# A change to a kernel

A Trainium2 kernel in raw Bass. Each change is traced through the code before it is run; then its result is given, and at the end why.

## The inputs

From the reference program:

~~~python
kernel_name = 'mk_conv_preact_d1_conv_nchw256_r4_c3fd2f'
_drawn_inputs = setup_inputs
def setup_inputs(seed: int=0):
    np.random.seed(seed)
    _w = jnp.asarray
    def _rec_inputs():
        import jax
        import jax.numpy as jnp
        _gk = jax.random.key(seed)
        x = -0.0001732 + 1 * jax.random.normal(jax.random.fold_in(_gk, 1), (8, 64, 48, 48), jnp.float32)
        return x
    x = _rec_inputs()
    def _L0_conv_setup():
        import jax, jax.numpy as jnp
        import numpy as np
        B, IN_C, OUT_C, K, S, H, W = (8, 64, 64, 3, 8, 48, 48)
        key = jax.random.key(seed)
        k1, k2, k3, k4, k5 = jax.random.split(key, 5)
        fan_in = IN_C * K * K
        return {'x': jax.random.normal(k1, (B, IN_C, H, W), jnp.float32), 'coupler_w': jax.random.normal(k2, (S, IN_C, 1, 1), jnp.float32) * 0.05, 'coupler_b': jax.random.normal(k3, (S,), jnp.float32) * 0.05, 'weight': jax.random.normal(k4, (OUT_C, IN_C, S, K, K), jnp.float32) * (1.0 / np.sqrt(fan_in)), 'bias': jax.random.normal(k5, (OUT_C,), jnp.float32) * 0.05}
    _L0_conv_all = _L0_conv_setup()
    _L0_conv_in = {k: v for k, v in _L0_conv_all.items() if k in ('coupler_w', 'coupler_b', 'weight', 'bias')}
    del _L0_conv_all
    return {'x': x, 'L0_conv_coupler_w': _L0_conv_in['coupler_w'], 'L0_conv_coupler_b': _L0_conv_in['coupler_b'], 'L0_conv_weight': _L0_conv_in['weight'], 'L0_conv_bias': _L0_conv_in['bias']}
def setup_inputs(seed=0):
    import zlib
    import numpy as np
    out = dict(_drawn_inputs(seed))
    spreads = {}
    factors = {'L0_conv_coupler_b': 3.982}
    for name, (base, spread) in spreads.items():
        noise = np.random.default_rng([zlib.crc32(name.encode()), seed]).standard_normal(out[name].shape)
        drawn = base * np.exp(spread * noise) if base else spread * noise
        out[name] = jnp.asarray(drawn.astype(out[name].dtype))
    for name, factor in factors.items():
        out[name] = (out[name] * factor).astype(out[name].dtype)
    return out
~~~

## The kernel

This version passes the check below. Parts that the changes do not touch are left out, as marked.

~~~python
from contextlib import ExitStack
from concourse import mybir
F32 = mybir.dt.float32
F16 = mybir.dt.float16
I32 = mybir.dt.int32
ALU = mybir.AluOpType
ACT = mybir.ActivationFunctionType
AX = mybir.AxisListType
P = 128
IMAGES, C, H, W = 8, 64, 48, 48
SETS, K = 8, 3
HW = H * W
ROUNDS = IMAGES // 2
PW = W // 2
PAIRS = H * PW
TPI = PAIRS // P
TILES = 2 * TPI
PADDED = (H + 2) * PW
N = SETS * C
POINTS = (1, 2, 0, 3)
NP = len(POINTS)
CHUNK = 384
CHUNKS = HW // CHUNK
LOADS = 3
EPS = 1e-5
X_SCALE = 512.0
W_TOP = 2.0 ** 14
TINY = 2.0 ** -100
W_TAILS_OF_POINT = ((3, 3), (5, 5), (7, 8), (9, 10))
FIRST_ROWS = 24
FIRST_PAIRS = FIRST_ROWS * PW
FIRST_TILES = 4
PIX = 2 * TILES
LOOK = 2
SETS_OF_BANKS = 3
WARM_SMALL = (28, 30)
WARM_WIDE = 10
W_STEPS = 8
PREP_CHAIN = 16
F_PARTS = 4
BIAS_TILES = 3
BIAS_PARTS = TPI // BIAS_TILES
TAIL_PARTS = 2
POINTS_AT = (5, 6, 7, 8)
HEADS_AT = (9, 10, 12, 13)
TAILS_TILE = (8, 9, 11, 12)
EDGES_AT = 11
LOAD_AT = 14
def program(nc, x, x_pix, weight, bias, coupler_w, coupler_b, matrices, out):
    with ExitStack() as ctx:
        def sb(name, shape, dt=F32):
            return ctx.enter_context(nc.sbuf_tensor(name, shape, dt))
        def sem(name):
            return ctx.enter_context(nc.semaphore(name))
        w_raw = sb("w_raw", [P, K, K, N])
        w_sum = sb("w_sum", [P, K, N])
        w_pts = sb("w_pts", [P, 2, K, N])
        w_head = sb("w_head", [P, NP, K, N], F16)
        w_tail = sb("w_tail", [P, NP, 2, N], F16)
        w_max_part = sb("w_max_part", [P, K])
        w_max = sb("w_max", [P, 2])
        tiny = sb("tiny", [P, 2])
        magnitude = sb("magnitude", [P, 2])
        inverse = sb("inverse", [P, 2])
        scale = sb("scale", [P, 2])
        half_scale = sb("half_scale", [P, 2])
        minus_half_scale = sb("minus_half_scale", [P, 2])
        undo = sb("undo", [P, 2])
        ones = sb("ones", [P, P])
        ones_exp = sb("ones_exp", [1, 1])
        cw_pair = sb("cw_pair", [P, 2, SETS])
        cw_pts = sb("cw_pts", [P, 2, 3, 2 * SETS], F16)
        cb_all = sb("cb_all", [P, SETS])
        bias_all = sb("bias_all", [P, C])
        mats = sb("mats", [P, 2, P])
        mean_mat, diff_mat = (mats[:, k, :] for k in range(2))
        minus_half = sb("minus_half", [P, 1])
        x_raw = sb("x_raw", [P, HW])
        stats = sb("stats", [P, CHUNKS, 6])
        mean_var = sb("mean_var", [P, 2])
        group = sb("group", [P, 3])
        mean = group[:, 0:1]
# ... lines 83 to 87 left out
        norm_scale = sb("norm_scale", [P, 1])
        v_pts = sb("v_pts", [P, NP, PAIRS])
        v_head = sb("v_head", [P, NP, PADDED], F16)
# ... lines 91 to 98 left out
        op_two = [sb(f"op_two{b}", [P, 2, PADDED], F16) for b in range(2)]
# ... lines 100 to 107 left out
        last_mixed = sb("last_mixed", [P, 2, C])
        bias_part = sb("bias_part", [P, BIAS_TILES * 2, C])
        y_out = [sb(f"y_out{b}", [P, TPI, 2, C]) for b in range(2)]
        pair = [ctx.enter_context(nc.psum_tensor(f"pair{s}", [P, 2, N], F32)) for s in range(SETS_OF_BANKS)]
        side = ctx.enter_context(nc.psum_tensor("side", [P, N], F32))
        w_bank = ctx.enter_context(nc.psum_tensor("w_bank", [P, N], F32))
        logit_ps = side[:, 0:PIX * SETS]
        group_ps = side[:, PIX * SETS:PIX * SETS + 3]
        mats_loaded = sem("mats_loaded")
        small_loaded = sem("small_loaded")
        w_loaded = [sem(f"w_loaded{r}") for r in range(K)]
        ready = sem("ready")
        cleared = sem("cleared")
        w_bounds = sem("w_bounds")
        w_chain = sem("w_chain")
        w_added = sem("w_added")
        w_sums = sem("w_sums")
        w_point1 = sem("w_point1")
        w_point2 = sem("w_point2")
        w_heads = [sem(f"w_heads{k}") for k in range(NP)]
        w_tails = sem("w_tails")
        w_minus = sem("w_minus")
        c_heads = sem("c_heads")
# ... lines 131 to 139 left out
        v_first = [sem(f"v_first{k}") for k in range(NP)]
        v_scaled = sem("v_scaled")
        edge_done = sem("edge_done")
        h_done = sem("h_done")
        t_done = sem("t_done")
        h_first = sem("h_first")
        t_first = sem("t_first")
        late_scaled = sem("late_scaled")
        first_in = [sem(f"first_in{g}") for g in range(2)]
# ... lines 149 to 176 left out
        def spread(ap, n):
            return ap.unsqueeze(2).to_broadcast([P, ap.shape[1], n])
        def point_operands(k, rows=slice(0, H)):
# ... lines 180 to 185 left out
        def x_part(m, k):
            cols = slice(k * (HW // LOADS), (k + 1) * (HW // LOADS))
            return x_raw[:, cols], x_pair[m, :, cols]
        block = ctx.enter_context(nc.Block())
        @block.sync
        def _(sp):
            def wait(signal, value):
                sp.wait_ge(signal, value)
                sp.nop(nofuse=True)
            def fill_ops(b, g, m):
                lo, pts = C * b, slice(2 * g, 2 * g + 2)
                heads = v_head[lo:lo + C, pts, :]
                wait(h_done, m * NP + 2 * g + 2)
                sp.dma_start(op[b][0:C, :, pts, :], heads.unsqueeze(1).to_broadcast([C, 2, 2, PADDED])) \
                    .then_inc(ops_in[b][g], 16)
                sp.dma_start(op[b][C:P, 1, pts, 0:PAIRS], heads[:, :, PW:PW + PAIRS]).then_inc(ops_in[b][g], 16)
                if g == 0:
                    sp.dma_start(op_two[b][C:P, :, :], v_head[lo:lo + C, 1, :].unsqueeze(1).to_broadcast([C, 2, PADDED])) \
                        .then_inc(ops_in[b][g], 16)
                else:
                    sp.dma_start(op_two[b][0:C, :, :], heads).then_inc(ops_in[b][g], 16)
                wait(t_done, m * NP + 2 * g + 2)
                sp.dma_start(op[b][C:P, 0, pts, :], v_tail[lo:lo + C, pts, :]).then_inc(ops_in[b][g], 16)
            def first_fill(g, part):
                pts = slice(2 * g, 2 * g + 2)
# ... lines 211 to 213 left out
                width = cols.stop - cols.start
                below = slice(0, FIRST_PAIRS) if part == 0 else slice(FIRST_PAIRS, PAIRS)
                above = slice(below.start + PW, below.stop + PW)
                heads = v_head[0:C, pts, :]
                wait(heads_made, 2 * g + 2)
                sp.dma_start(op[0][0:C, 0, pts, cols], heads[:, :, cols]).then_inc(landed, 16)
                sp.dma_start(op[0][0:C, 1, pts, cols], heads[:, :, cols]).then_inc(fifth, 16)
                sp.dma_start(op[0][C:P, 1, pts, below], heads[:, :, above]).then_inc(landed, 16)
                if g == 0:
                    sp.dma_start(op_two[0][C:P, :, cols], v_head[0:C, 1, cols].unsqueeze(1).to_broadcast([C, 2, width])) \
                        .then_inc(landed, 16)
                else:
                    sp.dma_start(op_two[0][0:C, :, cols], heads[:, :, cols]).then_inc(landed, 16)
                wait(tails_made, 2 * g + 2)
                sp.dma_start(op[0][C:P, 0, pts, cols], v_tail[0:C, pts, cols]).then_inc(landed, 16)
            def load_res(b, n):
                sp.dma_start(x_res[b].rearrange("p t a c -> p t (a c)"), x_pix_v[n, b, :, :, :]).then_inc(xres_in[b], 16)
            def last_store():
                sp.dma_start(out_v[ROUNDS - 1, 1, :, TPI - 1, :],
                             y_out[1][:, TPI - 1, :, :].rearrange("p a c -> p (a c)")).then_inc(stored[1], 16)
            def store(b, n, t0, t1):
                wait(out_done, n * TILES + b * TPI + t1 + 1)
                sp.dma_start(out_v[n, b, :, t0:t1, :],
                             y_out[b][:, t0:t1, :, :].rearrange("p t a c -> p t (a c)")).then_inc(stored[b], 16)
            for k in range(LOADS):
                sp.dma_start(*x_part(0, k)).then_inc(x_loaded[k], 16)
            sp.dma_start(mats[:, :, :], matrices).then_inc(mats_loaded, 16)
            for r in range(K):
                sp.dma_start(w_raw[:, r, :, :].rearrange("p b n -> p (b n)"), weight[:, r, :]).then_inc(w_loaded[r], 16)
            first_fill(0, 0)
            first_fill(1, 0)
# ... lines 245 to 247 left out
            def round_(n, more):
                wait(half_done, n * TILES + SETS_OF_BANKS)
                wait(out_done, n * TILES + 1)
                load_res(1, n)
                fill_ops(1, 0, n)
                fill_ops(1, 1, n)
                store(0, n, 0, TPI)
                if more:
                    load_res(0, n + 1)
                    wait(half_done, n * TILES + TPI + SETS_OF_BANKS)
                    fill_ops(0, 0, n + 1)
                    fill_ops(0, 1, n + 1)
                    store(1, n, 0, TPI)
                else:
                    store(1, n, 0, TPI - 2)
                    store(1, n, TPI - 2, TPI - 1)
                    for a in range(2):
                        wait(last_steps[a], 5)
                    last_store()
# ... lines 267 to 272 left out
        def _(pe):
            def group_sums(m):
                if not isinstance(m, int) or m:
                    pe.wait_ge(prep, m * PREP_CHAIN)
                pe.wait_ge(prep, m * PREP_CHAIN + 2)
                nc.tensor.matmul(group_ps[:, 0:2], mean_mat[:, :], mean_var[:, :], start=True, stop=True)
                nc.tensor.matmul(group_ps[:, 2:3], diff_mat[:, :], mean_var[:, 0:1], start=True, stop=True) \
                    .then_inc(group_done, 1)
            def logits(m):
                pe.wait_ge(h_done, m * NP + 2)
                pe.wait_ge(t_done, m * NP + 2)
                lg = logit_ps.rearrange("p (b t a s) -> p t a b s", b=2, t=TPI, a=2)
                for t in range(TPI):
                    at = slice(PW + t * P, PW + (t + 1) * P)
                    parts = [(v, k, c) for k in range(2) for v, c in ((v_head, 0), (v_head, 1), (v_tail, 0))]
                    for n, (v, k, c) in enumerate(parts):
                        last = nc.tensor.matmul(lg[:, t, :, :, :], v[:, k, at], cw_pts[:, c, 1 - k:3 - k, :],
                                                start=n == 0, stop=n == len(parts) - 1)
                last.then_inc(logit_done, 1)
# ... lines 292 to 310 left out
            def first_point(i, a, n, first=False):
                b, t = i // TPI, i % TPI
                pe.wait_ge(half_done, n * TILES + i + 1)
                point(b, a, t, pair[i % SETS_OF_BANKS][:, a, :], True, first).then_inc((m1_done, m2_done)[a], 1)
            def first_points(i, n, filled=False):
                if i % TPI == 0 or filled:
                    pe.wait_ge(ops_in[i // TPI][0], (n + 1) * 16 * F_PARTS)
                if filled:
                    pe.wait_ge(rest_in[0], 16)
                for a in range(2):
                    first_point(i, a, n)
            def last_points(i, n, begin=False):
# ... lines 323 to 325 left out
                elif t == 0 or (begin and i == FIRST_TILES):
                    pe.wait_ge(ops_in[b][1], (n + 1) * 16 * F_PARTS)
                if begin and i == FIRST_TILES:
                    pe.wait_ge(rest_in[1], 16)
                for a in range(2):
                    pe.wait_ge(seeded, n * 2 * TILES + 2 * i + a + 1 + 2 * LOOK)
                    point(b, 2 + a, t, pair[s][:, a, :], False, begin and i == 0).then_inc(y_done, 1)
            def round_(n, more, begin=False):
                for i in range(TILES):
                    last_points(i, n, begin)
                    if 0 < i < TILES - 2:
                        first_points(i + 2, n, begin and i + 2 == FIRST_TILES)
                    elif i >= TILES - 2 and more:
                        first_points(i + 2 - TILES, n + 1)
                    if more and i == 4:
                        group_sums(n + 1)
                    if more and i == 11:
                        logits(n + 1)
                if more:
                    first_points(2, n + 1)
            def warm_small(count):
                for k in range(count):
                    nc.tensor.matmul(w_bank[:, 2 * P:3 * P], ones[:, :], ones[:, :], start=True, stop=True)
            pe.wait_ge(ready, 1)
            warm_small(WARM_SMALL[0])
            pe.wait_ge(mats_loaded, 16)
            group_sums(0)
            warm_small(WARM_SMALL[1])
            pe.wait_ge(bounds_set, 2)
            pe.wait_ge(w_chain, 2)
            nc.tensor.matmul(w_bank[:, 0:2], ones[:, :], tiny[:, :], start=True, stop=False)
            nc.tensor.matmul(w_bank[:, 0:2], ones[:, :], w_max[:, :], start=False, stop=True).then_inc(w_added, 1)
            pe.wait_ge(h_first, 1)
            pe.wait_ge(w_chain, 3)
            for k in range(WARM_WIDE):
                nc.tensor.matmul(w_bank[:, :], v_head[:, 1, PW:PW + P], v_head[:, 1, PW:PW + N], start=True, stop=True)
            pe.wait_ge(first_in[0], 16 * (F_PARTS + 1))
            for i in range(2):
                first_point(i, 0, 0, i == 0)
            pe.wait_ge(c_tails, 1)
            pe.wait_ge(h_done, 1)
            pe.wait_ge(h_first, 2)
            pe.wait_ge(t_first, 2)
            logits(0)
            for i in range(2):
                first_point(i, 1, 0, i == 0)
            first_points(2, 0)
            round_(0, True, True)
            with pe.Fori(1, ROUNDS - 1) as n:
                round_(n, True)
            round_(ROUNDS - 1, False)
        @block.scalar
        def _(act):
            def edge(m, k):
                v_rows = v_pts[:, k, :].rearrange("p (h w) -> p h w", w=PW)
                x_rows = x_raw[:, :].rearrange("p (h w a) -> p h w a", w=PW, a=2)
                col, a = ((0, 1), (PW - 1, 0))[k - 2]
                act.activation(v_rows[:, :, col:col + 1], x_rows[:, :, col:col + 1, a], ACT.Identity,
                               bias=mean[:, 0:1], scale=-1.0).then_inc(edge_done, 1)
            def edges(m):
                act.wait_ge(scale_ready, m + 1)
                act.wait_ge(t_done, m * NP)
                for k in range(2, NP):
                    edge(m, k)
            def scaled_point(m, k):
                act.wait_ge(scale_ready, m + 1)
                act.wait_ge(v_done, (m - 1) * NP + k + 1)
                if k >= 2:
                    act.wait_ge(edge_done, m * 2 + k - 1)
                act.activation(v_pts[:, k, :], v_pts[:, k, :], ACT.Identity, bias=shift[:, 0:1] if k == 0 else 0.0,
                               scale=norm_scale[:, 0:1]).then_inc(v_scaled, 1)
            def input_heads(m, k):
                act.wait_ge(v_scaled, (m - 1) * NP + k + 1)
# ... lines 399 to 404 left out
            def first_heads(k, part):
                act.wait_ge(scale_ready, 1)
                act.wait_ge(v_first[k], ((1, 2), (2, 3), (2, 3), (2, 3))[k][part])
                if k >= 2 and part == 0:
                    edge(0, k)
                    act.wait_ge(edge_done, k - 1)
                lo, hi = ((0, FIRST_PAIRS), (FIRST_PAIRS, PAIRS))[part]
                act.activation(v_head[:, k, PW + lo:PW + hi], v_pts[:, k, lo:hi], ACT.Copy, scale=norm_scale[:, 0:1]) \
                    .then_inc((h_first, h_done)[part], 1)
            def exponentials(m):
                act.wait_ge(prep, m * PREP_CHAIN + 9)
                act.activation(mix[:, :, :], logit[:, :, :], ACT.Exp).then_inc(exp_done, 1)
            def load_ahead(m):
                act.wait_ge(edge_done, m * 2)
                if isinstance(m, int) and m == 1:
                    for k in range(NP):
                        act.wait_ge(v_first[k], 2 if k == 0 else LOADS)
                else:
                    act.wait_ge(v_done, (m - 1) * NP)
                act.dma_start(x_raw[:, :], x_pair[m, :, :]).then_inc(x_ahead, 16)
            def copy_m1(i, n):
                act.wait_ge(m1_done, n * TILES + i + 1)
                act.wait_ge(seeded, n * 2 * TILES + 2 * i + 2)
                act.activation(m1_sb[:, i % LOOK, :], pair[i % SETS_OF_BANKS][:, 0, :], ACT.Copy).then_inc(m1_copied, 1)
            def round_(n, more, ahead, copied=0):
                for i in range(TILES):
                    if i >= copied:
                        copy_m1(i, n)
                    if more and i == EDGES_AT:
                        edges(n + 1)
                    if more and i in HEADS_AT:
                        scaled_point(n + 1, HEADS_AT.index(i))
                        input_heads(n + 1, HEADS_AT.index(i))
                    if ahead and i == LOAD_AT:
                        load_ahead(n + 2)
                    if more and i == 15:
                        exponentials(n + 1)
            def w_heads_of(k, rows=slice(0, K)):
                if k < 2:
                    act.wait_ge((w_point1, w_point2)[k], (rows.stop, 1)[k])
                src = w_pts[:, k, rows, :] if k < 2 else w_raw[:, rows, 2 * (k - 2), :]
                act.activation(w_head[:, k, rows, :], src, ACT.Copy,
                               scale=half_scale[:, 0:1] if k < 2 else scale[:, 0:1]).then_inc(w_heads[k], 1)
            def bound_of(r):
                act.wait_ge(w_loaded[r], 16)
                if r:
                    act.wait_ge(w_bounds, r)
                act.activation(w_pts[0:C, 1, :, :], w_raw[0:C, r, :, :], ACT.Abs, accum_out=w_max_part[0:C, r:r + 1]) \
                    .then_inc(w_bounds, 1)
            act.dma_start(bias_all[:, :], bias.partition_broadcast(P)).then_inc(small_loaded, 16)
            act.dma_start(cb_all[:, :], coupler_b.partition_broadcast(P)).then_inc(small_loaded, 16)
            act.wait_ge(cleared, 1)
            for b in range(2):
                act.dma_start(cw_pair[C * b:C * b + C, b, :], coupler_w).then_inc(small_loaded, 16)
            act.wait_ge(ready, 1)
            act.activation(ones_exp[:, :], ones[0:1, 0:1], ACT.Exp)
            bound_of(0)
            first_heads(1, 0)
            bound_of(1)
            bound_of(2)
            first_heads(0, 0)
            act.wait_ge(w_chain, W_STEPS)
            w_heads_of(0, slice(0, 1))
            w_heads_of(0, slice(1, 2))
            w_heads_of(0, slice(2, 3))
            first_heads(1, 1)
            first_heads(0, 1)
            first_heads(2, 0)
            w_heads_of(1)
            first_heads(3, 0)
            w_heads_of(2)
            copy_m1(0, 0)
            w_heads_of(3)
            act.wait_ge(w_tails, 6)
            act.activation(w_tail[C:P, 3, 1, :], w_tail[C:P, 2, 1, :], ACT.Copy, scale=-1.0).then_inc(w_minus, 1)
            exponentials(0)
            copy_m1(1, 0)
# ... lines 482 to 488 left out
        def _(dve):
            def statistics(chunks):
                for k in chunks:
                    last = dve.bn_stats(stats[:, k, :], x_raw[:, k * CHUNK:(k + 1) * CHUNK])
                    if k == CHUNKS - 1:
                        last.then_inc(prep, 1)
            def aggregate(m):
                dve.wait_ge(prep, m * PREP_CHAIN + 1)
                dve.nop(nofuse=True)
                dve.bn_aggr(mean_var[:, :], stats[:, :, :]).then_inc(prep, 1)
# ... lines 499 to 506 left out
            def scale_and_shift(m):
                dve.wait_ge(rstd_done, m + 1)
                dve.wait_ge(h_done, m * NP)
                norm = dve.tensor_scalar(norm_scale[:, :], rstd[:, :], X_SCALE, None, ALU.mult)
                if isinstance(m, int) and m == 0:
                    norm.then_inc(scale_ready, 1)
                    return
                norm.then_inc(prep, 1)
                dve.wait_ge(prep, m * PREP_CHAIN + 6)
                dve.scalar_tensor_tensor(shift[:, :], mean[:, :], -2.0, norm_scale[:, :], ALU.mult, ALU.mult) \
                    .then_inc(scale_ready, 1)
            def with_bias(m):
                dve.wait_ge(logit_done, m + 1)
                dve.scalar_tensor_tensor(logit[:, :, :], logit_ps.rearrange("p (q s) -> p q s", s=SETS), undo[:, 1:2],
                                         cb_all[:, :].unsqueeze(1).to_broadcast([P, PIX, SETS]), ALU.mult, ALU.add) \
                    .then_inc(prep, 1)
            def maximum(m):
                dve.wait_ge(prep, m * PREP_CHAIN + 7)
                dve.tensor_reduce(top[:, :], logit[:, :, :], axis=AX.X, op=ALU.max).then_inc(prep, 1)
            def less_maximum(m):
                dve.wait_ge(prep, m * PREP_CHAIN + 8)
                dve.tensor_tensor(logit[:, :, :], logit[:, :, :], spread(top[:, :], SETS), ALU.subtract).then_inc(prep, 1)
            def add_up(m):
                dve.wait_ge(exp_done, m + 1)
                dve.tensor_reduce(total[:, :], mix[:, :, :], axis=AX.X, op=ALU.add).then_inc(prep, 1)
            def invert(m):
                dve.wait_ge(prep, m * PREP_CHAIN + 10)
                dve.reciprocal(total[:, :], total[:, :]).then_inc(prep, 1)
            def divide(m):
                dve.wait_ge(prep, m * PREP_CHAIN + 11)
                dve.tensor_tensor(logit[:, :, :], mix[:, :, :], spread(total[:, :], SETS), ALU.mult).then_inc(prep, 1)
            def add_up_again(m):
                dve.wait_ge(prep, m * PREP_CHAIN + 12)
                dve.tensor_reduce(top[:, :], logit[:, :, :], axis=AX.X, op=ALU.add).then_inc(prep, 1)
            def invert_again(m):
                dve.wait_ge(prep, m * PREP_CHAIN + 13)
                dve.reciprocal(top[:, :], top[:, :]).then_inc(prep, 1)
            def divide_again(m):
                dve.wait_ge(prep, m * PREP_CHAIN + 14)
                dve.tensor_tensor(mix[:, :, :], logit[:, :, :], spread(top[:, :], SETS), ALU.mult).then_inc(prep, 1)
            def selection(m, dst, signal):
                dve.wait_ge(prep, m * PREP_CHAIN + 15)
                dve.tensor_reduce(dst[1], mix[:, :, :], axis=AX.X, op=ALU.add).then_inc(prep, 1)
                dve.tensor_scalar(dst[0], mix[:, :, :], undo[:, 0:1], None, ALU.mult).then_inc(signal, 1)
            def seed(i, n, pixels=(0, 1)):
                plus, minus = (pair[i % SETS_OF_BANKS][:, a, :] for a in range(2))
                m1 = m1_sb[:, i % LOOK, :]
                if 0 in pixels:
                    dve.wait_ge(m2_done, n * TILES + i + 1)
                    dve.wait_ge(m1_copied, n * TILES + i + 1)
                    dve.tensor_tensor(plus, minus, m1, ALU.add).then_inc(seeded, 1)
                if 1 in pixels:
                    dve.tensor_tensor(minus, m1, minus, ALU.subtract).then_inc(seeded, 1)
            def sets_of(i, lo):
                return pair[i % SETS_OF_BANKS][:, :, lo * C:(lo + SETS // 2) * C].rearrange("p a (s c) -> p a s c", c=C)
            def weights_of(i, lo):
                return sel_w[:, 2 * i:2 * i + 2, lo:lo + SETS // 2].unsqueeze(3).to_broadcast([P, 2, SETS // 2, C])
# ... lines 564 to 583 left out
                def product(a):
                    dve.wait_ge(y_done, n * 2 * TILES + 2 * i + a + 1)
                    dve.tensor_tensor(last_prod[:, a, :, :],
                                      pair[i % SETS_OF_BANKS][:, a, :].rearrange("p (s c) -> p s c", c=C),
                                      spread(sel_w[:, 2 * i + a, :], C), ALU.mult).then_inc(last_steps[a], 1)
                def to_four(a):
                    dve.wait_ge(last_steps[a], 1)
                    dve.tensor_tensor(hf[:, a, :, :], last_prod[:, a, 0:SETS // 2, :],
                                      last_prod[:, a, SETS // 2:SETS, :], ALU.add).then_inc(last_steps[a], 1)
                def to_two(a):
                    dve.wait_ge(last_steps[a], 2)
                    dve.tensor_tensor(last_quarter[:, a, :, :], hf[:, a, 0:2, :], hf[:, a, 2:4, :], ALU.add) \
                        .then_inc(last_steps[a], 1)
                def to_one(a):
                    dve.wait_ge(last_steps[a], 3)
                    dve.tensor_tensor(last_mixed[:, a, :], last_quarter[:, a, 0, :], last_quarter[:, a, 1, :], ALU.add) \
                        .then_inc(last_steps[a], 1)
                def result(a):
                    dve.wait_ge(last_steps[a], 4)
                    dve.tensor_tensor(y_out[b][:, t, a, :], last_mixed[:, a, :], x_res[b][:, t, a, :], ALU.add) \
                        .then_inc(last_steps[a], 1)
# ... lines 605 to 614 left out
            def take_selection(n):
                dve.wait_ge(sel_done, n)
                dve.wait_ge(half_done, n * TILES + SETS_OF_BANKS)
                dve.wait_ge(bias_done, n * 2 * BIAS_PARTS)
                dve.tensor_copy(sel_now[:, :], sel_next[:, :]).then_inc(sel_copied, 1)
            def round_(n, more):
                for i in range(TILES):
                    if i == 0:
                        dve.wait_ge(sel_copied, n + 1)
                    if i + 1 < TILES or more:
                        multiply(i, n)
                        halve(i, n)
                    else:
                        last_tile(n)
                    if more and i == 1:
                        dve.wait_ge(x_ahead, (n + 1) * 16)
                        statistics(range(CHUNKS // 2))
                    if more and i == 2:
                        statistics(range(CHUNKS // 2, CHUNKS))
                    if more and i == 3:
                        aggregate(n + 1)
                    if more and i == 5:
                        group_variance(n + 1)
                    if more and i == 6:
                        scale_and_shift(n + 1)
                    if more and i == 12:
                        with_bias(n + 1)
                        maximum(n + 1)
                    if more and i == 13:
                        less_maximum(n + 1)
                    if more and i == 14:
                        add_up(n + 1)
                    if more and i == 14:
                        invert(n + 1)
                        divide(n + 1)
                    if more and i == 15:
                        add_up_again(n + 1)
                        invert_again(n + 1)
                    if more and i == 16:
                        divide_again(n + 1)
                        selection(n + 1, sel_next_parts, sel_done)
                    if i + 2 < TILES:
                        seed(i + 2, n)
                    elif more:
                        seed(i + 2 - TILES, n + 1)
                if more:
                    take_selection(n + 1)
            dve.memset(diff_sq[:, :], 0.0).then_inc(seeded, 2 * LOOK)
            dve.memset(var_eps[:, :], 0.0).then_inc(half_done, SETS_OF_BANKS)
            def first_point_tails():
                for r, lo, hi, slot in ((0, 0, C, 0), (1, C, P, 0), (2, 0, P, 1)):
                    dve.wait_ge(w_heads[0], r + 1)
                    dve.scalar_tensor_tensor(w_tail[lo:hi, 0, slot, :], w_pts[lo:hi, 0, r, :], half_scale[lo:hi, 0:1],
                                             w_head[lo:hi, 0, r, :], ALU.mult, ALU.subtract).then_inc(w_tails, 1)
            def second_point_tails():
                dve.wait_ge(w_heads[1], 1)
                for r, lo, hi, k, slot in ((0, 0, C, 1, 0), (1, C, P, 1, 0), (2, C, P, 2, 1)):
                    dve.scalar_tensor_tensor(w_tail[lo:hi, k, slot, :], w_pts[lo:hi, 1, r, :], half_scale[lo:hi, 0:1],
                                             w_head[lo:hi, 1, r, :], ALU.mult, ALU.subtract).then_inc(w_tails, 1)
            def kernel_sum(r):
                dve.wait_ge(w_loaded[r], 16)
                dve.tensor_tensor(w_sum[:, r, :], w_raw[:, r, 0, :], w_raw[:, r, 2, :], ALU.add).then_inc(w_sums, 1)
            def kernel_point1(r):
                dve.wait_ge(w_sums, r + 1)
                dve.tensor_tensor(w_pts[:, 0, r, :], w_sum[:, r, :], w_raw[:, r, 1, :], ALU.add).then_inc(w_point1, 1)
            def kernel_point2():
                dve.wait_ge(w_sums, K)
                dve.wait_ge(w_bounds, K)
                dve.tensor_tensor(w_pts[:, 1, :, :], w_sum[:, :, :], w_raw[:, :, 1, :], ALU.subtract).then_inc(w_point2, 1)
            def last_point_tails(k, part):
                dve.wait_ge(w_heads[k], 1)
                src = w_raw[:, :, 2 * (k - 2), :]
                if part == 0:
                    dve.scalar_tensor_tensor(w_tail[0:C, k, :, :], src[0:C, 0:K:2, :], scale[0:C, 0:1],
                                             w_head[0:C, k, 0:K:2, :], ALU.mult, ALU.subtract).then_inc(w_tails, 1)
                else:
                    dve.scalar_tensor_tensor(w_tail[C:P, k, 0, :], src[C:P, 1, :], scale[C:P, 0:1],
                                             w_head[C:P, k, 1, :], ALU.mult, ALU.subtract).then_inc(w_tails, 1)
            def coupler_parts():
                cw = cw_pair[:, :, :].rearrange("p b s -> p (b s)")
                cw_two = cw.unsqueeze(1).to_broadcast([P, 2, 2 * SETS])
                dve.wait_ge(w_chain, W_STEPS)
                dve.tensor_scalar(cw_pts[:, 0, 1:3, :], cw_two, half_scale[:, 1:2], None, ALU.mult)
                dve.tensor_scalar(cw_pts[:, 0, 0, :], cw, minus_half_scale[:, 1:2], None, ALU.mult).then_inc(c_heads, 1)
                dve.wait_ge(c_heads, 1)
                dve.scalar_tensor_tensor(cw_pts[:, 1, 1:3, :], cw_two, half_scale[:, 1:2], cw_pts[:, 0, 1:3, :],
                                         ALU.mult, ALU.subtract)
                dve.scalar_tensor_tensor(cw_pts[:, 1, 0, :], cw, minus_half_scale[:, 1:2], cw_pts[:, 0, 0, :],
                                         ALU.mult, ALU.subtract).then_inc(c_tails, 1)
            def first_input_point(part):
                rows = (slice(0, FIRST_ROWS), slice(FIRST_ROWS, H))[part]
                v_out, even, odd = point_operands(0, rows)
                dve.wait_ge(prep, 6)
                dve.wait_ge(scale_ready, 1)
                dve.scalar_tensor_tensor(v_out, even, twice_mean[:, 0:1], odd, ALU.subtract, ALU.add).then_inc(v_first[0], 1)
            def input_tails_of(k, part, nth):
                lo, hi = ((0, FIRST_PAIRS), (FIRST_PAIRS, PAIRS))[part]
                dve.wait_ge((h_first, h_done)[part], nth)
                dve.scalar_tensor_tensor(v_tail[:, k, PW + lo:PW + hi], v_pts[:, k, lo:hi], norm_scale[:, 0:1],
                                         v_head[:, k, PW + lo:PW + hi], ALU.mult, ALU.subtract) \
                    .then_inc((t_first, t_done)[part], 1)
            def weight_bound():
                dve.wait_ge(w_bounds, K)
                dve.tensor_reduce(w_max[0:C, 0:1], w_max_part[0:C, :], axis=AX.X, op=ALU.max).then_inc(w_chain, 1)
            def scales():
                dve.wait_ge(w_added, 1)
                dve.tensor_scalar(magnitude[:, :].bitcast(I32), w_bank[:, 0:2].bitcast(I32), 0x7F800000, None,
                                  ALU.bitwise_and).then_inc(w_chain, 1)
                dve.wait_ge(w_chain, 3)
                dve.reciprocal(inverse[:, :], magnitude[:, :]).then_inc(w_chain, 1)
                dve.tensor_scalar(undo[:, :], magnitude[:, :], 1.0 / (W_TOP * X_SCALE), None, ALU.mult).then_inc(w_chain, 1)
                dve.wait_ge(w_chain, 4)
                for dst, by in ((half_scale, W_TOP / 2), (minus_half_scale, -W_TOP / 2), (scale, W_TOP)):
                    dve.tensor_scalar(dst[:, :], inverse[:, :], by, None, ALU.mult).then_inc(w_chain, 1)
            dve.memset(tiny[:, :], TINY).then_inc(bounds_set, 1)
            dve.memset(w_max[C:P, 0:1], 0.0).then_inc(bounds_set, 1)
# ... lines 731 to 736 left out
                              apply_absolute_value=True).then_inc(w_chain, 1)
            group_variance(0)
            dve.tensor_scalar(twice_mean[:, :], group_ps[:, 0:1], 2.0, None, ALU.mult).then_inc(prep, 1)
            scale_and_shift(0)
            first_input_point(0)
            input_tails_of(1, 0, 1)
            kernel_sum(0)
            kernel_point1(0)
            first_input_point(1)
            kernel_sum(1)
            kernel_point1(1)
            weight_bound()
            scales()
            input_tails_of(0, 0, 2)
            kernel_sum(2)
            kernel_point1(2)
            coupler_parts()
            first_point_tails()
            kernel_point2()
            input_tails_of(1, 1, 1)
            input_tails_of(0, 1, 2)
            input_tails_of(2, 0, 3)
            second_point_tails()
            input_tails_of(3, 0, 4)
            with_bias(0)
            maximum(0)
            less_maximum(0)
            last_point_tails(2, 0)
            last_point_tails(2, 1)
            seed(0, 0)
            add_up(0)
            last_point_tails(3, 0)
            invert(0)
            last_point_tails(3, 1)
            divide(0)
            seed(1, 0, (0,))
# ... lines 773 to 781 left out
        def _(pool):
            def inverse_deviation(m):
                pool.wait_ge(prep, m * PREP_CHAIN + 5)
                pool.tensor_tensor(rstd[:, :], var_eps[:, :], minus_half[:, :], ALU.pow).then_inc(rstd_done, 1)
            def input_tails(m, k):
                pool.wait_ge(h_done, m * NP + k + 1)
                pool.wait_ge(first_in[k // 2], 16 * (F_PARTS + 1))
                pool.wait_ge(rest_in[k // 2], 16)
                for b in range(2):
# ... lines 791 to 797 left out
            def input_point(m, k):
                pool.wait_ge(x_ahead, m * 16)
                pool.wait_ge(t_done, m * NP - NP + 2 * (k // 2) + 2)
                v_out, left, right = point_operands(k)
                pool.tensor_tensor(v_out, left, right, ALU.add if k == 0 else ALU.subtract).then_inc(v_done, 1)
            def raw_point(k, j):
                rows = slice(j * (H // LOADS), (j + 1) * (H // LOADS))
                v_out, left, right = point_operands(k, rows)
                pool.tensor_tensor(v_out, left, right, ALU.subtract).then_inc(v_first[k], 1)
# ... lines 807 to 833 left out
            def round_(n, more):
                input_and_bias(0, 0, n)
                for i in range(TILES):
                    if i + 1 < TILES or more:
                        finish(i, n)
                    if more and i == 5:
                        inverse_deviation(n + 1)
                    if i + 1 < 2 * BIAS_PARTS:
                        input_and_bias((i + 1) // BIAS_PARTS, (i + 1) % BIAS_PARTS, n)
                    if more and i in POINTS_AT:
                        input_point(n + 1, POINTS_AT.index(i))
                    if more and i in TAILS_TILE:
                        input_tails(n + 1, TAILS_TILE.index(i))
# ... lines 847 to 849 left out
            for edge in (0, PW + PAIRS):
                pool.memset(v_head[:, :, edge:edge + PW], 0.0)
                last = pool.memset(v_tail[:, :, edge:edge + PW], 0.0)
            last.then_inc(ready, 1)
            pool.wait_ge(ready, 1)
            pool.memset(quarter[:, 0, 0, 0:1], 0.0).then_inc(half_used, LOOK)
# ... lines 856 to 859 left out
                pool.wait_ge(x_loaded[j], 16)
                for k in range(1, NP):
                    raw_point(k, j)
            pool.wait_ge(x_loaded[LOADS - 1], 16)
            raw_point(1, LOADS - 1)
            inverse_deviation(0)
            pool.wait_ge(w_heads[0], 1)
            for k in range(2, NP):
                raw_point(k, LOADS - 1)
            def late_tails(k):
                pool.wait_ge(h_done, k + 1)
                pool.wait_ge(t_done, k)
                cols = slice(PW + FIRST_PAIRS, PW + PAIRS)
                pool.tensor_tensor(v_pts[:, k, FIRST_PAIRS:PAIRS], v_pts[:, k, FIRST_PAIRS:PAIRS],
                                   norm_scale[:, 0:1].to_broadcast([P, PAIRS - FIRST_PAIRS]), ALU.mult).then_inc(late_scaled, 1)
                pool.wait_ge(late_scaled, k - 1)
                pool.tensor_tensor(v_tail[:, k, cols], v_pts[:, k, FIRST_PAIRS:PAIRS], v_head[:, k, cols],
                                   ALU.subtract).then_inc(t_done, 1)
            pool.wait_ge(sel_copied, 1)
            for k in range(2, NP):
# ... lines 880 to 884 left out
def kernel(x, L0_conv_coupler_w, L0_conv_coupler_b, L0_conv_weight, L0_conv_bias):
    import numpy as np
    import concourse.bacc as bacc
    from concourse.bass_utils import run_bass_kernel_spmd
    x = np.asarray(x)
    x_pix = x.transpose(0, 2, 3, 1).reshape(IMAGES, TPI, P, 2 * C)
    weight = np.tile(np.asarray(L0_conv_weight).transpose(1, 3, 4, 2, 0).reshape(C, K, K * N), (2, 1, 1))
    same_group = np.kron(np.eye(P // 2, dtype=np.float32), np.ones((2, 2), np.float32))
    eye = np.eye(P, dtype=np.float32)
    matrices = np.stack([0.5 * same_group, eye - 0.5 * same_group], axis=1)
    host = {
        "x": x,
        "x_pix": x_pix,
        "weight": weight,
        "bias": np.asarray(L0_conv_bias),
        "coupler_w": np.asarray(L0_conv_coupler_w).reshape(SETS, C).T,
# ... lines 901 to 905 left out
    args = {name: nc.dram_tensor(name, a.shape, F32, kind="ExternalInput").ap() for name, a in host.items()}
    out = nc.dram_tensor("out", x_pix.shape, F32, kind="ExternalOutput").ap()
# ... lines 908 to 911 left out
~~~

## The check

Each version is built for the chip and then run in the instruction-level simulator with its race detector on. The run must end, and the outputs must be finite and agree with the reference within bounds. A version can fail by a data race, a semaphore race, a deadlock, NaN or inf, wrong values, a read of memory that it has not written, or a refusal by the build. The simulator fills memory that was never written with NaN and refuses most reads of bytes that still belong to an earlier tile.

## Change 1, to the kernel above

~~~diff
--- before.py
+++ after.py
@@ -33,8 +33,8 @@
 PIX = 2 * TILES
 LOOK = 2
 SETS_OF_BANKS = 3
-WARM_SMALL = (28, 30)
-WARM_WIDE = 10
+WARM_SMALL = 28
+WARM_WIDE = 6
 W_STEPS = 8
 PREP_CHAIN = 16
 F_PARTS = 4
@@ -53,8 +53,8 @@
         def sem(name):
             return ctx.enter_context(nc.semaphore(name))
         w_raw = sb("w_raw", [P, K, K, N])
-        w_sum = sb("w_sum", [P, K, N])
-        w_pts = sb("w_pts", [P, 2, K, N])
+        w_junk = sb("w_junk", [P, K, N])
+        w_pt2 = sb("w_pt2", [P, K, N])
         w_head = sb("w_head", [P, NP, K, N], F16)
         w_tail = sb("w_tail", [P, NP, 2, N], F16)
         w_max_part = sb("w_max_part", [P, K])
@@ -72,8 +72,8 @@
         cw_pts = sb("cw_pts", [P, 2, 3, 2 * SETS], F16)
         cb_all = sb("cb_all", [P, SETS])
         bias_all = sb("bias_all", [P, C])
-        mats = sb("mats", [P, 2, P])
-        mean_mat, diff_mat = (mats[:, k, :] for k in range(2))
+        mats = sb("mats", [P, 3, P])
+        mean_mat, diff_mat, eye_mat = (mats[:, k, :] for k in range(3))
         minus_half = sb("minus_half", [P, 1])
         x_raw = sb("x_raw", [P, HW])
         stats = sb("stats", [P, CHUNKS, 6])
@@ -111,6 +111,7 @@
         pair = [ctx.enter_context(nc.psum_tensor(f"pair{s}", [P, 2, N], F32)) for s in range(SETS_OF_BANKS)]
         side = ctx.enter_context(nc.psum_tensor("side", [P, N], F32))
         w_bank = ctx.enter_context(nc.psum_tensor("w_bank", [P, N], F32))
+        w_pt1 = [pair[2][:, 0, :], pair[2][:, 1, :], pair[1][:, 1, :]]
         logit_ps = side[:, 0:PIX * SETS]
         group_ps = side[:, PIX * SETS:PIX * SETS + 3]
         mats_loaded = sem("mats_loaded")
@@ -121,7 +122,6 @@
         w_bounds = sem("w_bounds")
         w_chain = sem("w_chain")
         w_added = sem("w_added")
-        w_sums = sem("w_sums")
         w_point1 = sem("w_point1")
         w_point2 = sem("w_point2")
         w_heads = [sem(f"w_heads{k}") for k in range(NP)]
@@ -217,9 +217,12 @@
                 heads = v_head[0:C, pts, :]
                 wait(heads_made, 2 * g + 2)
                 sp.dma_start(op[0][0:C, 0, pts, cols], heads[:, :, cols]).then_inc(landed, 16)
-                sp.dma_start(op[0][0:C, 1, pts, cols], heads[:, :, cols]).then_inc(fifth, 16)
+                if g or part:
+                    sp.dma_start(op[0][0:C, 1, pts, cols], heads[:, :, cols]).then_inc(fifth, 16)
                 sp.dma_start(op[0][C:P, 1, pts, below], heads[:, :, above]).then_inc(landed, 16)
-                if g == 0:
+                if g == 0 and part == 0:
+                    pass
+                elif g == 0:
                     sp.dma_start(op_two[0][C:P, :, cols], v_head[0:C, 1, cols].unsqueeze(1).to_broadcast([C, 2, width])) \
                         .then_inc(landed, 16)
                 else:
@@ -347,29 +350,38 @@
                 for k in range(count):
                     nc.tensor.matmul(w_bank[:, 2 * P:3 * P], ones[:, :], ones[:, :], start=True, stop=True)
             pe.wait_ge(ready, 1)
-            warm_small(WARM_SMALL[0])
+            warm_small(WARM_SMALL)
             pe.wait_ge(mats_loaded, 16)
             group_sums(0)
-            warm_small(WARM_SMALL[1])
+            def kernel_point1(r, columns):
+                for kx in columns:
+                    last = nc.tensor.matmul(w_pt1[r], eye_mat[:, :], w_raw[:, r, kx, :], start=kx == 0, stop=kx == 1)
+                return last
+            pe.wait_ge(w_loaded[0], 16)
+            kernel_point1(0, (0, 2, 1)).then_inc(w_point1, 1)
+            pe.wait_ge(w_loaded[1], 16)
+            kernel_point1(1, (0, 2, 1)).then_inc(w_point1, 1)
+            pe.wait_ge(w_loaded[2], 16)
+            kernel_point1(2, (0,))
             pe.wait_ge(bounds_set, 2)
             pe.wait_ge(w_chain, 2)
             nc.tensor.matmul(w_bank[:, 0:2], ones[:, :], tiny[:, :], start=True, stop=False)
             nc.tensor.matmul(w_bank[:, 0:2], ones[:, :], w_max[:, :], start=False, stop=True).then_inc(w_added, 1)
+            kernel_point1(2, (2, 1)).then_inc(w_point1, 1)
             pe.wait_ge(h_first, 1)
             pe.wait_ge(w_chain, 3)
             for k in range(WARM_WIDE):
                 nc.tensor.matmul(w_bank[:, :], v_head[:, 1, PW:PW + P], v_head[:, 1, PW:PW + N], start=True, stop=True)
             pe.wait_ge(first_in[0], 16 * (F_PARTS + 1))
+            for i in range(3):
+                first_point(i, 0, 0, i == 0)
             for i in range(2):
-                first_point(i, 0, 0, i == 0)
+                first_point(i, 1, 0, i == 0)
             pe.wait_ge(c_tails, 1)
-            pe.wait_ge(h_done, 1)
             pe.wait_ge(h_first, 2)
             pe.wait_ge(t_first, 2)
             logits(0)
-            for i in range(2):
-                first_point(i, 1, 0, i == 0)
-            first_points(2, 0)
+            first_point(2, 1, 0)
             round_(0, True, True)
             with pe.Fori(1, ROUNDS - 1) as n:
                 round_(n, True)
@@ -441,15 +453,15 @@
                         exponentials(n + 1)
             def w_heads_of(k, rows=slice(0, K)):
                 if k < 2:
-                    act.wait_ge((w_point1, w_point2)[k], (rows.stop, 1)[k])
-                src = w_pts[:, k, rows, :] if k < 2 else w_raw[:, rows, 2 * (k - 2), :]
-                act.activation(w_head[:, k, rows, :], src, ACT.Copy,
-                               scale=half_scale[:, 0:1] if k < 2 else scale[:, 0:1]).then_inc(w_heads[k], 1)
+                    act.wait_ge((w_point1, w_point2)[k], rows.stop)
+                src = (w_pt1[rows.start], w_pt2[:, :, :], w_raw[:, :, 0, :], w_raw[:, :, 2, :])[k]
+                dst = w_head[:, k, rows.start, :] if k == 0 else w_head[:, k, :, :]
+                act.activation(dst, src, ACT.Copy, scale=half_scale[:, 0:1] if k < 2 else scale[:, 0:1]).then_inc(w_heads[k], 1)
             def bound_of(r):
                 act.wait_ge(w_loaded[r], 16)
                 if r:
                     act.wait_ge(w_bounds, r)
-                act.activation(w_pts[0:C, 1, :, :], w_raw[0:C, r, :, :], ACT.Abs, accum_out=w_max_part[0:C, r:r + 1]) \
+                act.activation(w_junk[0:C, :, :], w_raw[0:C, r, :, :], ACT.Abs, accum_out=w_max_part[0:C, r:r + 1]) \
                     .then_inc(w_bounds, 1)
             act.dma_start(bias_all[:, :], bias.partition_broadcast(P)).then_inc(small_loaded, 16)
             act.dma_start(cb_all[:, :], coupler_b.partition_broadcast(P)).then_inc(small_loaded, 16)
@@ -458,19 +470,24 @@
                 act.dma_start(cw_pair[C * b:C * b + C, b, :], coupler_w).then_inc(small_loaded, 16)
             act.wait_ge(ready, 1)
             act.activation(ones_exp[:, :], ones[0:1, 0:1], ACT.Exp)
+            def fill_beside():
+                pts, cols = slice(0, 2), slice(0, PW + FIRST_PAIRS)
+                act.wait_ge(h_first, 2)
+                act.dma_start(op[0][0:C, 1, pts, cols], v_head[0:C, pts, cols]).then_inc(first_in[0], 16)
+                act.dma_start(op_two[0][C:P, :, cols],
+                              v_head[0:C, 1, cols].unsqueeze(1).to_broadcast([C, 2, PW + FIRST_PAIRS])).then_inc(first_in[0], 16)
             bound_of(0)
             first_heads(1, 0)
             bound_of(1)
             bound_of(2)
-            first_heads(0, 0)
+            fill_beside()
             act.wait_ge(w_chain, W_STEPS)
-            w_heads_of(0, slice(0, 1))
-            w_heads_of(0, slice(1, 2))
-            w_heads_of(0, slice(2, 3))
+            for r in range(K):
+                w_heads_of(0, slice(r, r + 1))
+            w_heads_of(1)
             first_heads(1, 1)
             first_heads(0, 1)
             first_heads(2, 0)
-            w_heads_of(1)
             first_heads(3, 0)
             w_heads_of(2)
             copy_m1(0, 0)
@@ -661,26 +678,20 @@
                     take_selection(n + 1)
             dve.memset(diff_sq[:, :], 0.0).then_inc(seeded, 2 * LOOK)
             dve.memset(var_eps[:, :], 0.0).then_inc(half_done, SETS_OF_BANKS)
-            def first_point_tails():
-                for r, lo, hi, slot in ((0, 0, C, 0), (1, C, P, 0), (2, 0, P, 1)):
-                    dve.wait_ge(w_heads[0], r + 1)
-                    dve.scalar_tensor_tensor(w_tail[lo:hi, 0, slot, :], w_pts[lo:hi, 0, r, :], half_scale[lo:hi, 0:1],
-                                             w_head[lo:hi, 0, r, :], ALU.mult, ALU.subtract).then_inc(w_tails, 1)
+            def first_point_tail(r):
+                lo, hi, slot = ((0, C, 0), (C, P, 0), (0, P, 1))[r]
+                dve.wait_ge(w_heads[0], r + 1)
+                dve.scalar_tensor_tensor(w_tail[lo:hi, 0, slot, :], w_pt1[r][lo:hi, :], half_scale[lo:hi, 0:1],
+                                         w_head[lo:hi, 0, r, :], ALU.mult, ALU.subtract).then_inc(w_tails, 1)
             def second_point_tails():
                 dve.wait_ge(w_heads[1], 1)
                 for r, lo, hi, k, slot in ((0, 0, C, 1, 0), (1, C, P, 1, 0), (2, C, P, 2, 1)):
-                    dve.scalar_tensor_tensor(w_tail[lo:hi, k, slot, :], w_pts[lo:hi, 1, r, :], half_scale[lo:hi, 0:1],
+                    dve.scalar_tensor_tensor(w_tail[lo:hi, k, slot, :], w_pt2[lo:hi, r, :], half_scale[lo:hi, 0:1],
                                              w_head[lo:hi, 1, r, :], ALU.mult, ALU.subtract).then_inc(w_tails, 1)
-            def kernel_sum(r):
-                dve.wait_ge(w_loaded[r], 16)
-                dve.tensor_tensor(w_sum[:, r, :], w_raw[:, r, 0, :], w_raw[:, r, 2, :], ALU.add).then_inc(w_sums, 1)
-            def kernel_point1(r):
-                dve.wait_ge(w_sums, r + 1)
-                dve.tensor_tensor(w_pts[:, 0, r, :], w_sum[:, r, :], w_raw[:, r, 1, :], ALU.add).then_inc(w_point1, 1)
-            def kernel_point2():
-                dve.wait_ge(w_sums, K)
-                dve.wait_ge(w_bounds, K)
-                dve.tensor_tensor(w_pts[:, 1, :, :], w_sum[:, :, :], w_raw[:, :, 1, :], ALU.subtract).then_inc(w_point2, 1)
+            def kernel_point2(r):
+                dve.wait_ge(w_point1, r + 1)
+                dve.scalar_tensor_tensor(w_pt2[:, r, :], w_raw[:, r, 1, :], -2.0, w_pt1[r], ALU.mult, ALU.add) \
+                    .then_inc(w_point2, 1)
             def last_point_tails(k, part):
                 dve.wait_ge(w_heads[k], 1)
                 src = w_raw[:, :, 2 * (k - 2), :]
@@ -707,6 +718,11 @@
                 dve.wait_ge(prep, 6)
                 dve.wait_ge(scale_ready, 1)
                 dve.scalar_tensor_tensor(v_out, even, twice_mean[:, 0:1], odd, ALU.subtract, ALU.add).then_inc(v_first[0], 1)
+            def first_head():
+                dve.wait_ge(v_first[0], 1)
+                dve.wait_ge(h_first, 1)
+                dve.tensor_scalar(v_head[:, 0, PW:PW + FIRST_PAIRS], v_pts[:, 0, 0:FIRST_PAIRS], norm_scale[:, 0:1], None,
+                                  ALU.mult).then_inc(h_first, 1)
             def input_tails_of(k, part, nth):
                 lo, hi = ((0, FIRST_PAIRS), (FIRST_PAIRS, PAIRS))[part]
                 dve.wait_ge((h_first, h_done)[part], nth)
@@ -740,30 +756,29 @@
             scale_and_shift(0)
             first_input_point(0)
             input_tails_of(1, 0, 1)
-            kernel_sum(0)
-            kernel_point1(0)
+            first_head()
+            input_tails_of(0, 0, 2)
             first_input_point(1)
-            kernel_sum(1)
-            kernel_point1(1)
             weight_bound()
+            kernel_point2(0)
             scales()
-            input_tails_of(0, 0, 2)
-            kernel_sum(2)
-            kernel_point1(2)
+            kernel_point2(1)
+            first_point_tail(0)
+            kernel_point2(2)
+            first_point_tail(1)
+            first_point_tail(2)
+            second_point_tails()
             coupler_parts()
-            first_point_tails()
-            kernel_point2()
             input_tails_of(1, 1, 1)
             input_tails_of(0, 1, 2)
             input_tails_of(2, 0, 3)
-            second_point_tails()
             input_tails_of(3, 0, 4)
+            last_point_tails(2, 0)
+            last_point_tails(2, 1)
             with_bias(0)
             maximum(0)
+            seed(0, 0)
             less_maximum(0)
-            last_point_tails(2, 0)
-            last_point_tails(2, 1)
-            seed(0, 0)
             add_up(0)
             last_point_tails(3, 0)
             invert(0)
@@ -863,7 +878,6 @@
             pool.wait_ge(x_loaded[LOADS - 1], 16)
             raw_point(1, LOADS - 1)
             inverse_deviation(0)
-            pool.wait_ge(w_heads[0], 1)
             for k in range(2, NP):
                 raw_point(k, LOADS - 1)
             def late_tails(k):
@@ -891,7 +905,7 @@
     weight = np.tile(np.asarray(L0_conv_weight).transpose(1, 3, 4, 2, 0).reshape(C, K, K * N), (2, 1, 1))
     same_group = np.kron(np.eye(P // 2, dtype=np.float32), np.ones((2, 2), np.float32))
     eye = np.eye(P, dtype=np.float32)
-    matrices = np.stack([0.5 * same_group, eye - 0.5 * same_group], axis=1)
+    matrices = np.stack([0.5 * same_group, eye - 0.5 * same_group, eye], axis=1)
     host = {
         "x": x,
         "x_pix": x_pix,
~~~

### Trace

1. Hunks in order.
- Constants: `WARM_SMALL` becomes one number and `WARM_WIDE` becomes 6.
- SBUF: `w_sum`, `w_pts` give way to `w_junk`, `w_pt2`; `mats` grows to three matrices.
- PSUM: `w_pt1` names `pair[2][:,0]`, `pair[2][:,1]`, `pair[1][:,1]`. Semaphore `w_sums` goes.
- SP `first_fill`: for g=0, part 0, two DMAs are dropped.
- PE: `kernel_point1` by identity matmuls; first points reordered; one `h_done` wait removed.
- ACT: `w_heads_of` takes new sources, `bound_of` writes `w_junk`, `fill_beside` issues two DMAs, `first_heads(0, 0)` goes, `w_heads_of(1)` moves earlier.
- DVE: `first_point_tail`, `kernel_point2(r)`, `first_head`, and a new order.
- Pool: the `w_heads[0]` wait is removed. Host: the identity is stacked into `matrices`.

2. Space and shapes. Per partition, `w_sum`+`w_pts` was 6144+12288 bytes; `w_junk`+`w_pt2` is 12288, and `mats` adds 512, so SBUF shrinks. PSUM stays at 3·2+1+1 = 8 banks, and each `w_pt1[r]` is 512 fp32, exactly one bank. `matrices` is [128,3,128] and matches `mats[:, :, :]`.

3. The identity matmuls. `eye_mat` [128,128] and `w_raw[:, r, kx, :]` [128,512] are both fp32 in SBUF. For order (0,2,1), `start=kx == 0` is true on the first and `stop=kx == 1` on the last. For r=2, kx=0 comes first, then two matmuls into `w_bank`, then (2,1). Does the interleaved group clear the open one? The Trainium skill's PSUM page says a starting matmul clears bits only in its own bank; `w_bank` is another bank, so the sum in `pair[1][:,1]` survives. The inputs are present: `pe.wait_ge(mats_loaded, 16)` and each `w_loaded[r]` wait precede.

4. Values. `w_pt1` = w0+w2+w1, and `kernel_point2` forms w1·(-2)+`w_pt1` = w0+w2-w1, which is the old point 2. Its operands are one SBUF and one PSUM tensor, legal for the Vector engine. `first_point_tail` also has one PSUM input, and writes fp16 to SBUF. Heads and tails come from the same `w_pt1`, so they agree with each other.

5. Are the borrowed banks overwritten while still read? `first_point(2, 0, 0)` writes `pair[2][:,0]`, which is `w_pt1[0]`; `first_point(1, 1, 0)` writes `w_pt1[2]`; `first_point(2, 1, 0)` writes `w_pt1[1]`. The `half_done` wait is met at once by the initial 3, so it does not protect. The protection must come from the `first` call at i=0 on the same PE queue. `point` is partly left out, so the exact waits are unseen; point 0 needs `w_head[:, 0]` and `w_tail[:, 0]`, and `W_TAILS_OF_POINT` gives 3 for it. `w_tails` reaches 3 only after `first_point_tail(2)`. On DVE that follows all three `kernel_point2` and the other two tails, and each tail waited for its `w_heads[0]` read on ACT. The call at i=0 writes only `pair[0][:,0]`, which holds no kernel sum. All readers are therefore before the overwrite if point 0 waits for its own tails, as its operands demand.

6. Two engines reading one bank. After `w_chain` reaches 8, ACT runs `w_heads_of(0, r)` for r=0,1,2, while DVE runs `kernel_point2(1)`, tail(0), `kernel_point2(2)`. ACT needs only `w_point1`, so its read of r=2 can overlap DVE's `kernel_point2(2)` on `pair[1][:,1]`. The Trainium skill's PSUM page counts read against read as a collision on hardware. At about 0.6 µs per instruction the overlap is plausible. Neither access changes bytes, so values and memory order are unaffected; whether the race detector reports two reads of one bank is not shown. This stays an open risk.

7. PE writes against reads in these banks: `kernel_point1(2, (2, 1))` writes `pair[1][:,1]`, while DVE or ACT may read only r=0 or r=1, both in `pair[2]`. Readers of r=2 need `w_point1` 3, incremented by the last matmul of that group. No write meets a read.

8. `first_in[0]` count. SP now contributes heads, above and tails, which is 48; ACT's `fill_beside` contributes 32; the total is 80 = `16 * (F_PARTS + 1)`. The waits are for the full 80, so no partial mix can satisfy them. The lines choosing `landed`, `fifth` and `cols` are left out, but the old five DMAs had to reach the same 80. `fill_beside` reads columns 0 to PW+576: the edge was zeroed before `ready`, which ACT waited for; the rest is covered by `act.wait_ge(h_first, 2)`.

9. `h_first` now has two incrementers. ACT's `first_heads(1, 0)` gives 1. DVE's `first_head` waits for 1, then gives 2. ACT waits for 2 before it can reach `first_heads(2, 0)` and give 3. The order is total, so no semaphore race appears. `first_head` reads `norm_scale` after `scale_ready` was waited on in `first_input_point(0)`, and reads `v_pts` after `v_first[0]` 1; `input_tails_of(0, 0, 2)` waits for its result.

10. Deadlock trace. DVE: tails(1,0) needs ACT `first_heads(1, 0)`, which is before any new wait. `weight_bound` needs `bound_of(2)`, which precedes `fill_beside`. `kernel_point2(0)` needs PE's first sum, which waits only on `ready`, loads and group sums. `scales` needs `w_added`, for which PE needs `w_chain` 2, already given. ACT passes 8, gives `w_heads[0]` 1..3, and `w_heads_of(1)` needs `w_point2` 3, which DVE gives after tail(0). `second_point_tails` then gets `w_heads[1]`. Its `w_tails` counts are still 3, 6, then 8 and 10.

11. PE next runs its points 0 and 1, whose weights come before `coupler_parts` on DVE, and then waits for `c_tails`. `seed(0, 0)` needs `m2_done` 1 and `m1_copied` 1; ACT reaches `copy_m1(0, 0)` after `w_heads_of(2)`, with no need of logits. No cycle. `m1_done` and `m2_done` are still incremented in tile order 0,1,2.

12. Removed waits. PE's `h_done` 1 is subsumed: `logits(0)` waits for `h_done` 2 and `t_done` 2. Old `kernel_point2` waited for `w_bounds` because the bound's junk shared `w_pts`; `w_junk` has no other printed user. `bound_of(r)` still waits for the previous bound.

13. Pool's dropped `w_heads[0]` wait: `raw_point(k, 2)` writes rows 32..47 of `v_pts`, and `edge(0, k)` writes a column of all rows after only `v_first[k]` 2. The old wait came before both and did not order ACT's edge against Pool's write, so the change does not alter that pair; `point_operands` is partly left out. The readers of those rows wait for `v_first[k]` 3.

14. Weighing. No certain fault emerged. The riskiest new access is `first_point(2, 0, 0)` over `w_pt1[0]`, closed by `dve.wait_ge(w_heads[0], r + 1)` before the `w_tails` increment that point 0 needs. The residual doubt is the unordered ACT and DVE reads of one bank, together with the unseen waits in `point`. The forecast is a pass, with a bank conflict as the likeliest failure.

Verdict before the run: it passes the check (chance of passing: 74 in 100).

### Result

The version failed with a data race.

~~~text
PsumBankConflict: PSUM bank conflict (core 0): Activation READ(pair2) and the earlier DVE READ(pair2) both use PSUM bank 5, partitions 0-31, and nothing orders them: the earlier instruction is DVE instruction #31 and engine Activation is only synchronized with DVE instructions through #30.
Prior Instruction I-2366 : DVE TensorScalarPtr wait:S[w_point1]>=2 out=[dt.float32@w_pt2_set+512:[[1536, 128], [1, 512]]] in=[dt.float32@w_raw_set+2048:[[4608, 128], [1, 512]], -2, dt.float32@pair2_set+512:[[1024, 128], [1, 512]]] op0=AluOpType.mult reverse0=False op1=AluOpType.add reverse1=False apply_transpose=False is_tensor_scalar_addr=False is_scalar_tensor_tensor=True is_tensor_tensor_scan=False negate_second_output=False  update:S[w_point2]++1
Current Instruction I-1903 : ACT Activation wait:S[w_point1]>=2 out=[dt.float16@w_head_set+512:[[6144, 128], [1, 512]]] in=[dt.float32@pair2_set+512:[[1024, 128], [1, 512]], 0, dt.float32@half_scale_set:[[2, 128], [1, 1]], 0] func=ActivationFunctionType.Copy  update:S[w_heads0]++1
~~~

## Trying a fix

Step 6 found this. Bank 5 is `pair[2][:, 1, :]`: I-2366 (DVE #31) is `kernel_point2(1)`, I-1903 is `w_heads_of(0, slice(1, 2))`. Both wait for `w_point1` 2; ACT is synchronized through #30 only. `r=2` repeats it. ACT must wait for `w_point2` at `r + 1`.

~~~diff
--- before.py
+++ after.py
@@ -454,5 +454,5 @@
             def w_heads_of(k, rows=slice(0, K)):
                 if k < 2:
-                    act.wait_ge((w_point1, w_point2)[k], rows.stop)
+                    act.wait_ge(w_point2, rows.stop)
                 src = (w_pt1[rows.start], w_pt2[:, :, :], w_raw[:, :, 0, :], w_raw[:, :, 2, :])[k]
                 dst = w_head[:, k, rows.start, :] if k == 0 else w_head[:, k, :, :]
~~~

`w_point2` reaches `r + 1` after `kernel_point2(r)` read the bank, and through its wait after the PE sum. `first_point_tail(r)` already follows ACT's read. No cycle arises: `kernel_point2(r)` stands before `first_point_tail(r)` on DVE for every `r`, and `w_heads_of(1)` keeps its count of 3. The remaining risk is a hidden second fault where PE reuses the banks, since the waits in `point` are not printed. Chance of passing: 86 in 100.

The patched version passed the check.

The pass confirms that ordering ACT's reads of sums 1 and 2 after DVE's removes the conflict; the patched version was not run on a chip. This is a cure. It gives up the overlap of those reads. For `r=0`, `w_chain` already gave the order. "Step 6 found this" is too wide: it named only the `r=2` pair. "ACT must wait" is too: DVE waiting for `w_heads[0]` would also order a pair.

## Why change 1 failed

The deciding rule is on the Trainium skill's PSUM page: two engines in one bank and quadrant need an order, reads included. Before the change, `w_pts`, `w_sum` and `w_raw` all lay in SBUF, outside that rule. On silicon, overlapping ScalarE and VectorE reads raised `PSUM_COLLISION`, status 1004, and mostly returned wrong data; how often these reads overlap was not run.

The trace in hindsight. Step 6 reached the mechanism and then excused it. It named only sum 2 on `pair[1][:,1]`, although its own list had ACT on r=1 beside `kernel_point2(1)`.

From "Neither access changes bytes" it concluded that values are unaffected. The conclusion is false by the page it cited: colliding reads mostly return wrong data.

It also left open whether the detector reports two reads. The check does not name bank conflicts, but the cited rule includes read against read, and the result reports this pair as a data race. Looking for a wait between the two readers would have settled it: neither `w_chain` nor `w_point1` covers a DVE read issued after `scales()`.

Step 14's "No certain fault emerged" rests on that dismissal and falls with it. The sum 2 pair is a second instance in the failing version, and the patched version orders it with the same line. Its failure alone was not run.

To carry over. When a change moves an operand from SBUF into PSUM, list every TensorE, ScalarE and VectorE instruction that reads or writes its bank, and require an order between each pair on different engines that shares the bank and a 32-partition quadrant, two reads included. A wait shared on the producer orders neither reader against the other.
